# A change to a kernel

A Trainium2 kernel in raw Bass. Each change is traced through the code before it is run; then its result is given, and at the end why.

## The inputs

From the reference program:

~~~python
kernel_name = 'mk_xattn_ffn_d4_seqx_r8_5fcd25'
~~~

The reference program's inputs, by name, type and shape:

~~~text
x: float32 [8, 100, 128]
ctx_1024: float32 [8, 1444, 128]
mask_BxS2_bk0: bool [8, 1444]
mask_BxSxS2_if1: int32 [8, 100, 1444]
L0_xattn_Wq: float32 [128, 128]
L0_xattn_bq: float32 [128]
L0_xattn_Wkv: float32 [256, 128]
L0_xattn_bkv: float32 [256]
L0_xattn_gq: float32 [16, 8]
L0_xattn_gk: float32 [16, 8]
L0_xattn_Wo: float32 [128, 128]
L0_xattn_bo: float32 [128]
L0_ffn_gate_w: float32 [8, 128]
L0_ffn_w13_weight: float32 [8, 512, 128]
L0_ffn_w2_weight: float32 [8, 128, 256]
L1_xattn_Wq: float32 [128, 1024]
L1_xattn_Wk: float32 [128, 1024]
L1_xattn_Wv: float32 [128, 1024]
L1_xattn_Wo: float32 [1024, 128]
L1_ffn_Wq: float32 [128, 2560]
L1_ffn_Wkv: float32 [128, 5120]
L1_ffn_Ws: float32 [128, 40]
L1_ffn_Wd: float32 [128, 40]
L1_ffn_Wo: float32 [64, 640]
L2_xattn_Wq: float32 [128, 128]
L2_xattn_bq: float32 [128]
L2_xattn_Wk: float32 [128, 128]
L2_xattn_bk: float32 [128]
L2_xattn_Wv: float32 [128, 128]
L2_xattn_bv: float32 [128]
L2_xattn_Wo: float32 [128, 128]
L2_xattn_bo: float32 [128]
L2_ffn_gate_w: float32 [16, 128]
L2_ffn_w1: float32 [16, 128, 64]
L2_ffn_w3: float32 [16, 128, 64]
L2_ffn_w2: float32 [16, 64, 128]
L3_xattn_Wq: float32 [128, 128]
L3_xattn_bq: float32 [128]
L3_xattn_Wk: float32 [128, 128]
L3_xattn_bk: float32 [128]
L3_xattn_Wv: float32 [128, 128]
L3_xattn_bv: float32 [128]
L3_xattn_Wo: float32 [128, 128]
L3_xattn_bo: float32 [128]
L3_ffn_w_gate: float32 [128, 8]
L3_ffn_c_fc: float32 [8, 128, 384]
L3_ffn_c_proj: float32 [8, 192, 128]
~~~

## The kernel

This version passes the check below. Parts that the changes do not touch are left out, as marked.

~~~python
from contextlib import ExitStack
import concourse.bass as bass
from concourse import mybir
F32 = mybir.dt.float32
BF16 = mybir.dt.bfloat16
I32 = mybir.dt.int32
U8 = mybir.dt.uint8
ALU = mybir.AluOpType
ACT = mybir.ActivationFunctionType
AX = mybir.AxisListType.X
B = 8
T = 100
D = 128
S = 1444
H = 16
CT = 12
CW = 128
SP_ = CT * CW
NCH = 3
CH = 482
KN = NCH * CH
PAIRS = H // 2
DH = 8
GROUPS = 4
GH = H // GROUPS
GW = GH * T
VW = DH + 1
PARTS = 3
K_SEQ = (0, 1, 2, 0, 1, 0)
STACK = 6 * 16
BIAS_ROW = STACK
ROWS = BIAS_ROW + 3
PAD_ROW = 64
NEG = -float(2 ** 30)
LOWEST = -3.0e38
P_SLOTS = 8
SMALL = (0, 2, 3)
SLOTS = 4 * B
STEPS = GROUPS * CT
LEAD = 4
AHEAD = GH * NCH + LEAD
END = 1 << 30
MOE = {0: (8, 16, 8), 2: (16, 8, 4), 3: (8, 12, 6)}
CAPACITY = 512
SH, SE, SD, SK = 8, 5, 64, 3
SQ = SH * SE * SD
Z_HEADS = 5
def layer(s):
    return s // B
def elem(s):
    return s % B
KEYS_AT = {16: (15, 9, (1, 3, 5)), 17: (15, 40, (1, 7, 9)), 18: (16, 14, (1, 3, 5)), 19: (17, 0, (1, 3, 5))}
def key_lane(t):
    slot, first, _ = KEYS_AT.get(t, (t - 2, 0, None))
    return STEPS * slot + first
def key_steps(t):
    return (1, 2, 4) if t < 2 else KEYS_AT.get(t, (0, 0, (1, 4, 7)))[2]
def key_banks(t):
    return (6, 7, 6) if t < 2 else (6, 6, 6)
def norm_steps(t):
    return (14, 14, 16) if t < 2 else (16, 18, 20)
def side_at(t):
    return STEPS * (t - 1) if t else -2 * STEPS
def value_steps(t):
    return (24, 25, 26, 27) if t in (2 * B, 2 * B + 1) else (13, 16, 18, 20)
def value_banks(t):
    return (6, 7, 6, 7) if t in (2 * B, 2 * B + 1) else (6, 7, 7, 7)
def context_in(t):
    return ("ctxT_in2" if t == 2 * B + 1 else f"ctxT_in{t % 2}"), t
KEYED = [t for t in range(SLOTS) if layer(t) != 1]
def last_values(s):
    return "values", s, GROUPS - 1, CT - 1 if layer(s) == 1 else 2
UPS = {0: ((24, 6), (27, 7), (29, 6), (32, 7), (34, 6), (37, 7), (42, 7), (44, 6)),
       2: ((24, 6), (27, 7), (30, 6), (33, 7)),
       3: ((24, 6), (27, 7), (29, 6), (32, 7), (37, 6), (37, 7))}
DOWNS = {0: ((39, 6), (50, 7)), 2: ((36, 6), (39, 7), (41, 6), (44, 7)), 3: ((43, 6), (43, 7), (46, 6), (46, 7))}
HM = 6
def pieces(l, up, down):
    return sorted([(at + up, "up", i) for i, (at, _) in enumerate(UPS[l])] +
                  [(at + down, "down", k) for k, (at, _) in enumerate(DOWNS[l])])
def down_units(l):
    if l == 0:
        return [(4 * k + 3, [(e, [(2 * e, 0, 128), (2 * e + 1, 0, 128)]) for e in range(4 * k, 4 * k + 4)])
                for k in (0, 1)]
    if l == 2:
        return [(2 * k + 1, [(2 * m + s, [(m, 64 * s, 64)]) for m in range(4 * k, 4 * k + 4)])
# ... lines 87 to 93 stand in the diff
    def __init__(self, nc, ctx, known):
        self.nc, self.ctx, self.known = nc, ctx, known
        self.sems, self.count, self.mark, self.unit = {}, {}, {}, {}
        self.units = {6: 0, 7: 0}
    def sem(self, name):
        if name not in self.sems:
            self.sems[name] = self.ctx.enter_context(self.nc.semaphore(name))
        return self.sems[name]
    def result(self):
        return dict(self.mark), dict(self.unit)
    def did(self, name, *key, by=1):
        self.count[name] = self.count.get(name, 0) + by
        self.mark[(name,) + key] = self.count[name]
        return self.sem(name), by
    def seen(self, name, *key):
        return self.sem(name), self.known[0][(name,) + key] if self.known else 1
    def so_far(self, name):
        return self.sem(name), self.count[name]
    def take(self, bank, *key):
        n = self.units[bank]
        self.units[bank] = n + 1
        self.unit[key] = (bank, n + 1)
        return n
    def filled(self, *key):
        return self.sem(f"fill{self.unit[key][0]}"), 1
    def full(self, *key):
        bank, n = self.known[1][key] if self.known else (6, 1)
        return self.sem(f"fill{bank}"), n
    def emptied(self, *key):
        bank, n = self.known[1][key] if self.known else (6, 1)
        return self.sem(f"read{bank}"), 1
    def empty(self, *key):
        bank, n = self.known[1][key] if self.known else (6, 1)
        return self.sem(f"read{bank}"), n
    def bank_of(self, *key):
        return self.known[1][key][0] if self.known else 6
def lane(jobs):
    for base, job in jobs:
        for at in job:
            yield base + at
class Weave:
    def __init__(self, *lanes):
        self.lanes = [[-END, g] for g in lanes]
    def run(self, step):
        for one in self.lanes:
            while one[0] <= step:
                one[0] = next(one[1], END)
def build(nc, a, known):
    with ExitStack() as ctx:
        st = Marks(nc, ctx, known)
        did, seen, so_far = st.did, st.seen, st.so_far
        filled, full, emptied, empty = st.filled, st.full, st.emptied, st.empty
        def sb(name, shape, dt=F32):
            return ctx.enter_context(nc.sbuf_tensor(name, shape, dt))
        ident = sb("ident", [128, 128])
        identb = sb("identb", [128, 128], BF16)
        headsum = sb("headsum", [128, 128])
        expand = sb("expand", [3 * 32, 128])
        picks = sb("picks", [128, GH, VW])
        eps6 = sb("eps6", [128, 1])
        own_dims = sb("own_dims", [128, 2, 16])
        before = sb("before", [128, 128])
        earlier = sb("earlier", [128, 16, 16])
        ones = sb("ones", [128, 128])
        half_power = sb("half_power", [128, 16])
        gqk = sb("gqk", [128, 2, 128])
        pad_keys = sb("pad_keys", [128, 1])
        lift = sb("lift", [128, 2, CW], BF16)
        early = sb("early", [128, 6432])
        switch_w = sb("switch_w", [128, 2 * SQ])
        wide_w = sb("wide_w", [128, 4, 1024])
        qt_odd = sb("qt_odd", [128, H * T])
        w = {}
        for l in SMALL:
            for n, c in (("wq", 128), ("wk", 128), ("wv", H * VW), ("wo", 128),
                         ("bq", 128), ("bk", 1), ("bv", H * VW), ("bo", 128), ("gw", MOE[l][0])):
                w[n, l] = sb(f"{n}{l}", [128, c])[:, :]
        w["wa", 0], w["wb", 0] = early[:, 0:2048], early[:, 2048:4096]
        w["w2", 0] = early[:, 4096:6144].rearrange("p (m n) -> p m n", n=128)
        w["wa", 2], w["wb", 2] = wide_w[:, 0, :], wide_w[:, 1, :]
# ... lines 174 to 204 left out
        oT = sb("oT", [128, 8 * T])
        over_sums = sb("over_sums", [128, 2 * T])
# ... lines 207 to 254 left out
        bank = [ctx.enter_context(nc.psum_tensor(f"bank{i}", [128, 512], F32)) for i in range(8)]
        as_bf16 = [bank[i][:, :].bitcast(BF16) for i in range(8)]
        heads_ps = bank[5][0:T, 0:H * VW]
        wide_ps, sums_ps = bank[5][:, 0:2 * T], bank[5][:, 2 * T:4 * T]
# ... lines 259 to 270 left out
        def _(sp):
# ... lines 272 to 275 left out
            def keys_out(t):
                sp.wait_ge(*seen("k_parts", t))
                if t >= 2 and layer(t - 2) != 1:
                    for g in range(GROUPS):
# ... lines 280 to 297 left out
            def contexts():
                for t in range(2, SLOTS):
                    if t == 2 * B + 1:
                        continue
                    if layer(t - 2) == 1:
                        yield STEPS * (t - 1) + 1
                        sp.wait_ge(*seen("scores", t - 2, GROUPS - 1, CT - 1))
# ... lines 305 to 318 left out
            def key_loads():
                for t in KEYED:
                    for g in range(GROUPS):
                        yield max(out_at(t) + 1, STEPS * (t - 1) + CT * (g + 1) if t and layer(t - 1) != 1 else -END)
                        keys_in(t, g)
            def weights():
# ... lines 325 to 337 left out
                sp.wait_ge(*seen("scores", 2 * B - 1, GROUPS - 1, CT - 1))
# ... lines 339 to 359 left out
            def masks():
                for t in range(3 * B, SLOTS):
# ... lines 362 to 367 left out
            def results():
                for p in range(3 * B, SLOTS):
# ... lines 370 to 387 left out
            for j in range(-2 * STEPS, (SLOTS + 2) * STEPS):
# ... lines 389 to 391 left out
        def _(pool):
# ... lines 393 to 401 left out
            def keys(t):
# ... lines 403 to 408 left out
                for ch in range(NCH):
# ... lines 410 to 412 left out
                    ins = pool.tensor_tensor(Kp[:, 2, cols], Kf[:, cols], Kp[:, 1, cols], ALU.subtract)
# ... lines 414 to 477 left out
            def add_up(s, g, c):
# ... lines 479 to 481 left out
                if c == 0:
                    if (s, g) > (B, 1):
                        pool.wait_ge(*seen("sums", s - (g < 2), (g - 2) % GROUPS))
# ... lines 485 to 488 left out
            side = Weave(lane((STEPS * (p + 1), ffn(p)) for p in range(SLOTS)),
                         lane((side_at(t), prepare(t)) for t in range(SLOTS)),
# ... lines 491 to 493 left out
            for j in range(-2 * STEPS, (SLOTS + 2) * STEPS):
                s, k = divmod(j, STEPS)
                if 0 <= s < SLOTS and layer(s) == 1:
# ... lines 497 to 499 left out
        def _(pe):
# ... lines 501 to 587 left out
            def ffn(p):
                l = layer(p)
                if l == 1:
                    yield 8
                    ps = unit(7, "y", p)
                    pe.wait_ge(*seen("oT", p, GROUPS - 1))
                    for n in range(8):
                        mm = pe.matmul(ps[0:T, 0:D], oT[:, n * T:(n + 1) * T], w["wo", 1][:, n * 128:(n + 1) * 128],
# ... lines 596 to 762 left out
            def shift_T(t, g):
                if g == 1:
                    if t and layer(t - 1) != 1:
                        pe.wait_ge(*seen("heads_taken", t - 1))
                    elif t:
                        pe.wait_ge(*seen("oT", t - 1, GROUPS - 1))
                elif layer(t if g else t - 1) == 1 and (t, g) != (B, 0):
                    pe.wait_ge(*(seen("oT", t, g - 2) if g else seen("oT", t - 1, GROUPS - 2)))
# ... lines 771 to 782 left out
            def scores(s, g, c):
# ... lines 784 to 792 left out
                if (s, t) == (B, LIFTED[0]):
# ... lines 794 to 812 left out
            def values(s, g, u):
                pe.wait_ge(*seen("exp", s, g, 4 * u + 3))
                if u == 0:
                    if g:
                        pe.wait_ge(*seen("o_copied", s, g - 1))
                    elif s:
                        pe.wait_ge(*seen("o_copied", s - 1, GROUPS - 1))
# ... lines 820 to 832 left out
            def heads_out(s, g):
# ... lines 834 to 838 left out
                mm.then_inc(*did("heads", s, g))
            def wide_values(s, g, c):
                pe.wait_ge(*seen("exp", s, g, c))
                if c == 0:
                    if g:
                        pe.wait_ge(*seen("o_copied", s, g - 1))
                    else:
                        pe.wait_ge(*seen("o_copied", s - 1, GROUPS - 1))
# ... lines 847 to 850 left out
            def wide_sums(s, g):
                pe.wait_ge(*seen("p_added", s, g, CT - 1))
                if (s, g) != (2 * B - 1, GROUPS - 1):
                    pe.wait_ge(*(seen("shift", s, g + 1) if g < GROUPS - 1 else seen("shift", s + 1, 0)))
                for i in range(GH):
                    r = 64 * (i % 2)
                    mm = pe.matmul(sums_ps[r:r + 64, (i // 2) * T:(i // 2 + 1) * T], ones[0:CW, 0:64],
                                   accP[0:CW, g % 2, i * T:(i + 1) * T], start=True, stop=True, skip_group_check=True)
                mm.then_inc(*did("sums", s, g))
            def wide_heads(s, g):
# ... lines 861 to 866 left out
                mm.then_inc(*did("heads", s, g))
# ... lines 868 to 872 left out
            side = Weave(lane((STEPS * (p + 1), ffn(p)) for p in range(SLOTS)),
                         lane((STEPS * (p + 1), experts(p)) for p in range(SLOTS) if layer(p) != 1),
                         lane((STEPS * (p + 1), switch_out(p)) for p in range(B, 2 * B)),
                         lane((side_at(t), prepare(t)) for t in range(SLOTS)),
                         lane((key_lane(t), keys(t)) for t in KEYED),
                         lane((side_at(t), values_in(t)) for t in KEYED))
            for j in range(-2 * STEPS, (SLOTS + 2) * STEPS):
                s, k = divmod(j, STEPS)
                g, c = divmod(k, CT)
                if 0 <= s < SLOTS:
                    scores(s, g, c)
                ps_, pg = divmod(s * GROUPS + g - 1, GROUPS)
                ns, ng = divmod(s * GROUPS + g + 1, GROUPS)
                if c == 10 and 0 <= ns < SLOTS:
                    shift_T(ns, ng)
                if 0 <= s < SLOTS and layer(s) != 1 and c in (6, 10):
                    values(s, g, c // 4 - 1)
                if 0 <= ps_ < SLOTS and layer(ps_) != 1:
                    if c == 2:
                        values(ps_, pg, 2)
                    if c == 7:
                        heads_out(ps_, pg)
                if 0 <= s < SLOTS and layer(s) == 1 and c >= 5:
                    for n in {5: (0, 1), 6: (2, 3)}.get(c, (c - 3,)):
                        wide_values(s, g, n)
                if 0 <= ps_ < SLOTS and layer(ps_) == 1:
                    if c < 3:
                        wide_values(ps_, pg, c + 9)
                    if c == 4:
                        wide_sums(ps_, pg)
                    if c == 6:
                        wide_heads(ps_, pg)
                if 0 <= j + AHEAD < SLOTS * STEPS:
# ... lines 906 to 908 left out
        def _(act):
            act.preload_act_table_set("natural_log_exp_and_others")
            act.wait_ge(*seen("setup"))
            def keys(t):
# ... lines 913 to 915 left out
                for ch in range(NCH):
# ... lines 917 to 919 left out
                    if ch == 0:
                        if t == 2 * B:
                            act.wait_ge(*seen("scores", t - 2, GROUPS - 1, CT - 1))
# ... lines 923 to 937 left out
                if l == 0:
                    yield 9
                    if t > 1:
                        act.preload_act_table_set("natural_log_exp_and_others")
                    yield 11
                    act.wait_ge(*full("k_ss", t))
                    act.activation(ktmp[0:96, 0:CH], unit_ps("k_ss", t)[0:96, 0:CH], ACT.Ln, bias=eps6[0:96, 0:1],
                                   scale=1.0 / DH).then_inc(*emptied("k_ss", t))
                    act.wait_ge(*empty("k_ss", t))
                    act.activation(ktmp[0:96, 0:CH], ktmp[0:96, 0:CH], ACT.Exp, scale=-0.5).then_inc(*did("k_rms", t))
# ... lines 948 to 967 left out
            def prepare(t):
                l = layer(t)
                if l != 1:
# ... lines 971 to 979 left out
                    if t >= 2:
                        act.wait_ge(*seen("max_scores", t - 2, STEPS - 1))
                        act.wait_ge(*seen("scores", t - 2, GROUPS - 1, CT - 1))
# ... lines 983 to 991 left out
                act.activation(qTh[:, 0:400], unit_ps("qh", t, 0)[:, 0:400], ACT.Copy, scale=0.125).then_inc(*emptied("qh", t, 0))
                for half in (0, 1):
                    yield 16 + 4 * half
                    act.wait_ge(*full("qt", t, 2 * half))
                    if t == B:
                        act.wait_ge(*seen("k_parts", t - 1))
                        act.wait_ge(*seen("scores", t - 2, GROUPS - 1, CT - 1))
                        act.wait_ge(*seen("max_scores", t - 2, STEPS - 1))
                    else:
                        act.wait_ge(*seen("max_scores", t - 2, STEPS - 1))
                        act.wait_ge(*seen("scores", t - 2, GROUPS - 1, CT - 1))
# ... lines 1003 to 1007 left out
                    cols = slice(800 * half, 800 * half + 800)
                    act.activation(qtb[t % 2][:, cols], qt[t % 2][:, cols], ACT.Copy).then_inc(*did("qtb", t, half))
            def ffn(p):
                l = layer(p)
                if l == 1:
                    yield from switch(p)
                    return
                yield 12
                act.wait_ge(*full("attnT", p))
                act.activation(attnT[:, :], unit_ps("attnT", p)[:, 0:T], ACT.Copy).then_inc(*emptied("attnT", p))
                yield 28
                act.wait_ge(*seen("top", p))
                act.activation(ex[:, 0:MOE[l][0]], lg[:, 0:MOE[l][0]], ACT.Exp, bias=small[:, 0:1]).then_inc(*did("route_exp", p))
            def experts(p):
                l = layer(p)
                for at, what, i in pieces(l, 1, 1):
                    if what == "up":
                        yield at
                        act.wait_ge(*full("up", p, i))
                        if i >= HM:
                            act.wait_ge(*full("down", p, 0))
                        elif p and layer(p - 1) != 1:
                            act.wait_ge(*full("down", p - 1, len(DOWNS[layer(p - 1)]) - 1))
                        act.activation(hm[:, i % HM, :], unit_ps("up", p, i)[:, 0:2 * T], ACT.Tanh, scale=0.5
                                       ).then_inc(*did("tanh", p, i))
            def switch(p):
                yield 19
                act.wait_ge(*seen("gates_z", p))
                act.activation(ex[:, 0:80], lg[:, 0:80], ACT.Exp, scale=-1.0).then_inc(*did("gates_exp", p))
                for which, dst, at in ((0, sqT, 32), (1, skT, 37)):
                    yield at
                    act.wait_ge(*full("sT", p, which))
                    act.activation(dst, unit_ps("sT", p, which)[:, 0:400], ACT.Copy).then_inc(*emptied("sT", p, which))
                yield 42
                act.wait_ge(*seen("self_shifted", p, 1))
                act.activation(sc, sc, ACT.Exp, scale=float(SD) ** -0.5).then_inc(*did("self_exp", p))
                yield 44
                for n in (0, 1):
                    act.wait_ge(*full("pT", p, n))
                    act.activation(pT[:, n * 400:(n + 1) * 400], unit_ps("pT", p, n)[0:T, 0:400], ACT.Copy
                                   ).then_inc(*emptied("pT", p, n))
            def switch_out(p):
                yield 59
                act.wait_ge(*full("zT", p))
                act.activation(szT[:, 0:2 * T], unit_ps("zT", p)[:, 0:2 * T], ACT.Copy).then_inc(*did("zT_wide", p))
                act.activation(szT[0:64, 2 * T:3 * T], unit_ps("zT", p)[0:64, 2 * T:3 * T], ACT.Copy).then_inc(*did("zT_rest", p))
                act.wait_ge(*seen("zT_wide", p))
                act.wait_ge(*seen("zT_rest", p))
                act.sem_inc(*emptied("zT", p))
            def exps(s, g, c):
                n = (g * CT + c) % P_SLOTS
                if on_vector(s, g * CT + c):
                    act.wait_ge(*seen("shifted", s, g, c))
                    act.activation(P[0:CW, n, :], P[0:CW, n, :], ACT.Exp).then_inc(*did("exp", s, g, c))
                    return
                act.wait_ge(*seen("scores", s, g, c))
                t = STEPS * s + g * CT + c - P_SLOTS
                if t >= 0:
                    os, k = divmod(t, STEPS)
                    og, oc = divmod(k, CT)
                    if layer(os) == 1:
                        act.wait_ge(*seen("values", os, og, oc))
                        act.wait_ge(*seen("p_added", os, og, oc))
                    else:
                        act.wait_ge(*seen("values", os, og, oc // 4))
                act.activation(P[0:CW, n, :], bank[c % 2][0:CW, 0:GW], ACT.Exp).then_inc(*did("exp", s, g, c))
            def shift(t, g):
                if (t, g) == (B, 0):
                    act.wait_ge(*full("first_shift", t))
                    act.activation(shifts[:, g % 2, :], unit_ps("first_shift", t)[:, 0:GW], ACT.Copy).then_inc(*emptied("first_shift", t))
                    act.activation(lifts[STACK:STACK + 1, g % 2, :], unit_ps("first_shift", t)[STACK:STACK + 1, 0:GW], ACT.Copy
                                   ).then_inc(*did("shift", t, g))
                    act.wait_ge(*empty("first_shift", t))
                    act.sem_inc(*did("shift", t, g))
                    return
                act.wait_ge(*seen("shift_ps", t, g))
                if layer(t) == 1:
                    act.activation(shifts[:, g % 2, :], bank[5][:, 0:GW], ACT.Copy).then_inc(*did("shift", t, g))
                    act.activation(lifts[STACK:STACK + 1, g % 2, :], bank[5][STACK:STACK + 1, 0:GW], ACT.Copy
                                   ).then_inc(*did("shift", t, g))
# ... lines 1088 to 1093 stand in the diff
                else:
                    act.wait_ge(*seen("values", s, g, 2))
                if (s, g) != (0, 0):
                    act.wait_ge(*(seen("heads", s, g - 1) if g else seen("heads", s - 1, GROUPS - 1)))
                act.activation(Osb[:, :], bank[4][:, 0:GW], ACT.Copy).then_inc(*did("o_copied", s, g))
            act.wait_ge(*full("expand"))
            act.activation(expand[:, :], unit_ps("expand")[0:96, 0:128], ACT.Copy, scale=0.5).then_inc(*emptied("expand"))
            side = Weave(lane((STEPS * (p + 1), ffn(p)) for p in range(SLOTS)),
                         lane((STEPS * (p + 1), experts(p)) for p in range(SLOTS) if layer(p) != 1),
                         lane((STEPS * (p + 1), switch_out(p)) for p in range(B, 2 * B)),
                         lane((side_at(t), prepare(t)) for t in range(SLOTS)),
                         lane((key_lane(t), keys(t)) for t in KEYED),
                         lane((side_at(t), values_in(t)) for t in KEYED))
            for j in range(-2 * STEPS, (SLOTS + 2) * STEPS):
                s, k = divmod(j, STEPS)
                g, c = divmod(k, CT)
                if 0 <= s < SLOTS:
                    exps(s, g, c)
# ... lines 1112 to 1117 stand in the diff
                side.run(j)
        @block.vector
        def _(dve):
            V_ = nc.vector
            V_.memset(eps6[:, :], 1e-6).then_inc(*did("setup"))
            dve.wait_ge(*seen("first_in"))
            V_.tensor_copy(identb[:, :], ident[:, :]).then_inc(*did("setup"))
            dve.wait_ge(*seen("const_in"))
            V_.tensor_tensor(gqk[:, 0, :], gqk[:, 0, :], gqk[:, 1, :], ALU.mult).then_inc(*did("constants"))
            dve.wait_ge(*seen("mrow_in"))
            V_.tensor_scalar(mrow, mrow_in.bitcast(U8), 0.0, NEG, ALU.is_equal, ALU.mult).then_inc(*did("mrow_ready"))
            V_.tensor_scalar(pad_keys[:, :], before[:, S % CW:S % CW + 1], 1.0, -NEG, ALU.subtract, ALU.mult).then_inc(*did("constants"))
            dve.wait_ge(*so_far("constants"))
            dve.wait_ge(*seen("x_in"))
            def link(ins, order):
                ins.then_inc(*did(order))
                return so_far(order)
            def norm(n, s, X, order, at, copy):
                m = link(V_.bn_stats(bn[n][:, :], X), order)
                yield at + 0.4
                dve.wait_ge(*m)
                m = link(V_.bn_aggr(mv[n][:, :], bn[n][:, :]), order)
                yield at + 0.8
                dve.wait_ge(*m)
                V_.tensor_scalar(rstd[n][:, :], mv[n][:, 1:2], 1e-5, None, ALU.add).then_inc(*did(f"ln_var_{n}", s))
                yield at + 2.4
                dve.wait_ge(*seen(f"ln_rstd_{n}", s))
                V_.tensor_scalar(xn[n][:, :], X, mv[n][:, 0:1], rstd[n][:, 0:1], ALU.subtract, ALU.mult
                                 ).then_inc(*did(f"xn_{n}", s))
                yield copy
                dve.wait_ge(*full("xnT", n, s))
            def prepare(t):
                l = layer(t)
                X = x[:, elem(t), :]
                yield 0
                if t >= B:
                    dve.wait_ge(*seen("x_out", t - B))
                yield from norm("S", t, X, "order_S", 0, 7)
                V_.tensor_copy(xnT["S"][:, :], unit_ps("xnT", "S", t)[:, 0:T]).then_inc(*emptied("xnT", "S", t))
                if l == 1:
                    yield 12
                    dve.wait_ge(*full("qh", t, 1))
                    if t == B:
                        dve.wait_ge(*full("qs", t - 1, 1))
                    else:
                        dve.wait_ge(*full("qt", t - 1, 3))
                    V_.tensor_scalar(qTh[:, 400:800], unit_ps("qh", t, 1)[:, 0:400], 0.125, None, ALU.mult
                                     ).then_inc(*emptied("qh", t, 1))
                    for half in (0, 1):
                        yield 17 + 4 * half
                        dve.wait_ge(*full("qt", t, 2 * half + 1))
                        if t == B:
                            dve.wait_ge(*seen("k_parts", t - 1))
                        else:
                            dve.wait_ge(*seen("max_scores", t - 2, STEPS - 1))
                            if t > B + 1:
                                dve.wait_ge(*seen("scores", t - 2, GROUPS - 1, CT - 1))
                        V_.tensor_copy(of_parity(qt[t % 2], half, 1),
                                       unit_ps("qt", t, 2 * half + 1)[:, 0:400].rearrange("p (j q) -> p j q", j=4)
                                       ).then_inc(*emptied("qt", t, 2 * half + 1))
                    return
                if l == 3:
                    yield 6
                    dve.wait_ge(*seen("mask_in", t))
                    if t >= 3 * B + 2:
                        dve.wait_ge(*seen("max_chunk", t - 2, STEPS - 1))
                        dve.wait_ge(*seen("scores", t - 2, GROUPS - 1, CT - 1))
                    if t == 3 * B:
                        V_.tensor_copy(eyes[0:T, :, :], ident[0:T, 0:T].unsqueeze(1).to_broadcast([T, GH, T])).then_inc(*did("eyes"))
                    V_.tensor_scalar(absent[t % 2], mask_in, 0.0, NEG, ALU.is_equal, ALU.mult).then_inc(*did("absent", t))
                yield 10
                dve.wait_ge(*full("q", t))
                ps = unit_ps("q", t)[0:T, 0:D]
                V_.tensor_tensor(qn[:, :], ps, w["bq", l][0:T, :], ALU.add).then_inc(*emptied("q", t))
                if l == 0:
                    yield 10.2
                    dve.wait_ge(*empty("q", t))
                    m = link(V_.tensor_tensor(q2[:, :], qn[:, :], qn[:, :], ALU.mult), "order_S")
                    yield 10.6
                    dve.wait_ge(*m)
                    m = link(V_.reduce_sum(qss[:, :], q2[:, :].rearrange("p (h d) -> p h d", h=H), AX), "order_S")
# ... lines 1199 to 1203 left out
                    m = link(V_.tensor_tensor(q2[:, :].rearrange("p (h d) -> p h d", h=H),
# ... lines 1205 to 1208 left out
                    m = link(V_.tensor_tensor(qn[:, :], q2[:, :], gqk[0:T, 0, :], ALU.mult), "order_S")
# ... lines 1210 to 1216 left out
                m = link(V_.tensor_tensor(qm.rearrange("t (p e) r -> t p e r", e=2),
# ... lines 1218 to 1225 left out
                m = link(V_.tensor_tensor(qm, qm, Qz[:, :, 0, :], ALU.subtract), "order_S")
# ... lines 1227 to 1234 left out
                if t >= 2:
                    dve.wait_ge(*seen("max_scores", t - 2, STEPS - 1))
                    dve.wait_ge(*seen("scores", t - 2, GROUPS - 1, CT - 1))
# ... lines 1238 to 1249 left out
            def ranks(src, groups, n, keep, dst, cmp, order, at, step):
# ... lines 1251 to 1258 left out
                k = link(V_.tensor_tensor(eq, other, own, ALU.is_equal), order)
                yield at + 2 * step
                dve.wait_ge(*k)
                k = link(V_.tensor_tensor(eq, eq, earlier[0:T, 0:n, 0:n].unsqueeze(1).to_broadcast([T, groups, n, n]),
# ... lines 1263 to 1265 left out
                k = link(V_.tensor_tensor(cmp[:, 0, 0:m], cmp[:, 0, 0:m], cmp[:, 1, 0:m], ALU.add), order)
                yield at + 4 * step
                dve.wait_ge(*k)
                k = link(V_.reduce_sum(rank[:, 0:groups * n], cmp[:, 0, 0:m].rearrange("t (g j) -> t g j", j=n), AX), order)
                yield at + 5 * step
                dve.wait_ge(*k)
                k = link(V_.tensor_scalar(dst, rank[:, 0:groups * n], float(keep) - 0.5, None, ALU.is_lt), order)
                yield at + 6 * step
                dve.wait_ge(*k)
            def ffn(p):
# ... lines 1276 to 1292 left out
                dve.wait_ge(*seen("heads", p, GROUPS - 1))
                o3 = heads_ps.rearrange("t (h d) -> t h d", h=H)
                m = link(V_.reciprocal(rsum[:, :], o3[:, :, DH:VW].rearrange("t h d -> t (h d)")), F)
# ... lines 1296 to 1307 left out
                m = link(V_.tensor_tensor(X, X, yb[:, :], ALU.add), F)
# ... lines 1309 to 1323 left out
                m = link(V_.reduce_sum(small[:, 1:2], ex[:, 0:e], AX), F)
                yield 29.3
                dve.wait_ge(*m)
                m = link(V_.reciprocal(small[:, 2:3], small[:, 1:2]), F)
                yield 29.6
                dve.wait_ge(*m)
                m = link(V_.tensor_scalar(ex[:, 0:e], ex[:, 0:e], small[:, 2:3], None, ALU.mult), F)
                yield 29.9
                dve.wait_ge(*m)
                if l == 0:
                    m = link(V_.reduce_max(gsc[:, 0:4], ex[:, 0:8].rearrange("t (g n) -> t g n", g=4), AX), F)
# ... lines 1335 to 1337 left out
                    m = link(V_.tensor_tensor(ex[:, 0:8].rearrange("t (g n) -> t g n", g=4),
# ... lines 1339 to 1344 left out
                m = link(V_.tensor_tensor(ex[:, 0:e], ex[:, 0:e], msk[:, 0:e], ALU.mult), F)
# ... lines 1346 to 1356 left out
                else:
                    yield at + 0.4
                    dve.wait_ge(*m)
                    m = link(V_.reduce_sum(small[:, 1:2], ex[:, 0:e], AX), F)
                    yield at + 0.8
                    dve.wait_ge(*m)
                    m = link(V_.reciprocal(small[:, 2:3], small[:, 1:2]), F)
# ... lines 1364 to 1366 left out
            def experts(p):
# ... lines 1368 to 1370 left out
                for at, what, i in pieces(l, 3, 2):
                    yield at
                    if what == "up":
# ... lines 1374 to 1376 left out
                        m = link(V_.scalar_tensor_tensor(h_, h_, 1.0, ps[:, 2 * T:4 * T], ALU.add, ALU.mult), "order_G")
# ... lines 1378 to 1382 left out
                    else:
# ... lines 1384 to 1388 left out
                        for n, (e, _) in enumerate(outs):
                            ins = V_.scalar_tensor_tensor(X, ps[0:T, n * D:(n + 1) * D], comb[:, e:e + 1], X, ALU.mult, ALU.add)
                            if n < len(outs) - 1:
                                m = link(ins, "order_G")
# ... lines 1393 to 1398 left out
            def switch(p):
# ... lines 1400 to 1411 left out
                m = link(V_.tensor_scalar(ex[:, 0:80], ex[:, 0:80], 1.0, None, ALU.add), F)
                dve.wait_ge(*m)
                m = link(V_.reciprocal(ex[:, 0:80], ex[:, 0:80]), F)
                yield 20.9
                dve.wait_ge(*m)
                m = link(V_.tensor_tensor(comb[:, 0:80], ex[:, 0:80], msk[:, 0:80], ALU.mult), F)
# ... lines 1418 to 1435 left out
                for n in (0, 1):
# ... lines 1437 to 1439 left out
                    m = link(V_.reduce_max(small[:, 0:4], s3, AX), F)
# ... lines 1441 to 1443 left out
                                     ).then_inc(*emptied("self", p, n))
                    dve.wait_ge(*empty("self", p, n))
                    dve.sem_inc(*did("self_shifted", p, n))
                yield 43
                dve.wait_ge(*seen("self_exp", p))
                m = link(V_.reduce_sum(rsum[:, 0:8], sc.rearrange("t (h k) -> t h k", h=SH), AX), F)
                yield 43.4
                dve.wait_ge(*m)
                m = link(V_.reciprocal(rsum[:, 0:8], rsum[:, 0:8]), F)
                yield 46
                dve.wait_ge(*m)
                dve.wait_ge(*full("self_out", p))
                V_.tensor_tensor(so.rearrange("t (h d) -> t h d", h=SH),
                                 unit_ps("self_out", p)[0:T, :].rearrange("t (h d) -> t h d", h=SH),
                                 rsum[:, 0:8].unsqueeze(2).to_broadcast([T, SH, SD]), ALU.mult
                                 ).then_inc(*emptied("self_out", p))
                dve.wait_ge(*empty("self_out", p))
                dve.sem_inc(*did("self_normed", p))
                for h in range(Z_HEADS):
                    yield 46.3 + 0.5 * h
                    ins = V_.tensor_tensor(kept_heads[:, h * 320:(h + 1) * 320].rearrange("t (e d) -> t e d", e=SE),
                                           so[:, h * SD:(h + 1) * SD].unsqueeze(1).to_broadcast([T, SE, SD]),
                                           msk[:, 40 + 5 * h:45 + 5 * h].unsqueeze(2).to_broadcast([T, SE, SD]),
                                           ALU.mult)
                    m = link(ins, F)
                yield 49
                dve.wait_ge(*m)
                for q in (0, 1):
                    yield 50 + 2 * q
                    cols = slice(160 * q, 160 * q + 160)
                    V_.reduce_sum(sz[:, cols], kept_heads[:, 0:Z_HEADS * 320].rearrange("t (h n) -> t n h", h=Z_HEADS)[:, cols, :],
                                  AX).then_inc(*did("z_sums", p))
            def switch_out(p):
                X = x[:, elem(p), :]
                yield 57
                dve.wait_ge(*seen("z_sums", p))
                dve.wait_ge(*seen("z_part", p, SH - 1))
                V_.tensor_tensor(sz, sz, sz_part, ALU.add).then_inc(*did("switch_z", p))
                yield 61
                dve.wait_ge(*full("y1", p))
                V_.tensor_tensor(X, X, unit_ps("y1", p)[0:T, 0:D], ALU.add).then_inc(*emptied("y1", p))
                dve.wait_ge(*empty("y1", p))
                dve.sem_inc(*did("x_out", p))
            def maxima(t, n):
                g, k = divmod(n, GH * NCH)
                i, ch = divmod(k, NCH)
                l = layer(t)
                dve.wait_ge(*seen("max_scores", t, n))
                src = bank[2 + n % 2][0:T, 0:CH]
                if l == 3:
                    if n == 0:
                        dve.wait_ge(*seen("absent", t))
                    if (t, n) >= (3 * B, 2):
                        dve.wait_ge(*seen("max_chunk", t - (n < 2), (n - 2) % STEPS))
                    V_.tensor_tensor_reduce(masked[:, n % 2, :], src, absent[t % 2][:, ch * CH:(ch + 1) * CH],
                                            1.0, LOWEST, ALU.add, ALU.max, mxp[:, GH * g + i, ch:ch + 1]
                                            ).then_inc(*did("max_chunk", t, n))
                else:
                    V_.reduce_max(mxp[:, GH * g + i, ch:ch + 1], src, AX).then_inc(*did("max_chunk", t, n))
                if k == GH * NCH - 1:
                    dve.wait_ge(*seen("max_chunk", t, n))
                    V_.tensor_reduce(MZ[:, :, :, :].rearrange("t p e k -> t p (e k)")[:, 2 * g:2 * g + 2, 1:6:4],
                                     mxp[:, 4 * g:4 * g + 4, :].rearrange("t (p e) c -> t p e c", e=2), AX, ALU.max, negate=True
                                     ).then_inc(*did("maxima", t, g))
            def subtract(s, g, c):
                dve.wait_ge(*seen("scores", s, g, c))
                if c == 0 or not on_vector(s, g * CT + c - 1):
                    dve.wait_ge(*seen("shift", s, g))
                os, k = divmod(STEPS * s + g * CT + c - P_SLOTS, STEPS)
                og, oc = divmod(k, CT)
                if layer(os) == 1:
                    dve.wait_ge(*seen("values", os, og, oc))
                    dve.wait_ge(*seen("p_added", os, og, oc))
                else:
                    dve.wait_ge(*seen("values", os, og, oc // 4))
                dst = P[0:CW, (g * CT + c) % P_SLOTS, :]
                src = bank[c % 2][0:CW, 0:GW]
                if c == CT - 1:
                    V_.scalar_tensor_tensor(dst, src, pad_keys[:, 0:1], shifts[:, g % 2, :], ALU.add, ALU.add
                                            ).then_inc(*did("shifted", s, g, c))
# ... lines 1524 to 1535 stand in the diff
                         lane((STEPS * (p + 1), switch_out(p)) for p in range(B, 2 * B)),
                         lane((side_at(t), prepare(t)) for t in range(SLOTS)),
                         lane((key_lane(t), keys(t)) for t in range(B)))
            for j in range(-2 * STEPS, (SLOTS + 2) * STEPS):
                s, k = divmod(j, STEPS)
                g, c = divmod(k, CT)
                if 0 <= s < SLOTS and on_vector(s, k):
                    subtract(s, g, c)
                side.run(j)
                if 0 <= j + AHEAD < SLOTS * STEPS:
                    maxima(*divmod(j + AHEAD, STEPS))
                ps_, pg = divmod(s * GROUPS + g - 1, GROUPS)
                if c == 7 and 0 <= ps_ < SLOTS and layer(ps_) == 1:
                    wide_out(ps_, pg)
        return st.result()
def layout(i):
    import numpy as np
    f = np.float32
    r = lambda v: np.ascontiguousarray(v)
    wide = lambda v: r(np.broadcast_to(np.asarray(v)[None, :], (128, v.shape[0])))
    once_more = lambda v: r(np.concatenate([v, v[-1:]], 0))
    rows = np.minimum(np.arange(SP_), S - 1)
    ctx = np.asarray(i["ctx_1024"])[:, rows]
    a = {
        "x": once_more(i["x"]),
        "ctxT": once_more(ctx.transpose(0, 2, 1)),
        "ctxN": r(ctx.reshape(B, CT, CW, D).transpose(0, 2, 1, 3)),
        "mask": r(np.asarray(i["mask_BxSxS2_if1"])[:, :, rows]),
        "ident": np.eye(128, dtype=f),
    }
    m = np.zeros((B, 1, SP_), np.uint8)
    m[:, 0, :S] = np.asarray(i["mask_BxS2_bk0"]).view(np.uint8)
    a["mrow"] = once_more(m.view(np.int32))
    p = np.arange(128)
    a["headsum"] = (p[:, None] // DH == p[None, :] // DH).astype(f)
    picks = np.zeros((128, GH, VW), f)
    for k in range(GH):
        for d in range(VW):
            picks[p % 32 == (VW * k if k < 3 else 0) + d, k, d] = 1
    a["picks"] = picks
    own = np.zeros((128, 2, 16), f)
    own[:, 0, :DH] = own[:, 1, DH:] = DH ** -0.5
    a["own_dims"] = own
    a["before"] = (p[:, None] < p[None, :]).astype(f)
    q = np.arange(16)
    a["earlier"] = r(np.broadcast_to((q[None, :] < q[:, None]).astype(f)[None], (128, 16, 16)))
    pad = np.zeros((1, SP_), f)
    pad[:, S:] = NEG
    a["padrow_f"] = pad
    def values(v):
        v = v.reshape(v.shape[0], H, DH)
        return r(np.concatenate([v, np.zeros((v.shape[0], H, 1), f)], 2).reshape(v.shape[0], H * VW))
    def value_bias(v):
        v = v.reshape(1, H, DH)
        v = np.concatenate([v, np.ones((1, H, 1), f)], 2).reshape(H * VW)
        return wide(v)
    for l, wq, bq, wk, bk, wv, bv, wo in (
        (0, i["L0_xattn_Wq"].T, i["L0_xattn_bq"], i["L0_xattn_Wkv"][:128].T, i["L0_xattn_bkv"][:128],
         i["L0_xattn_Wkv"][128:].T, i["L0_xattn_bkv"][128:], i["L0_xattn_Wo"].T),
        (2, i["L2_xattn_Wq"], i["L2_xattn_bq"], i["L2_xattn_Wk"], i["L2_xattn_bk"],
         i["L2_xattn_Wv"], i["L2_xattn_bv"], i["L2_xattn_Wo"]),
        (3, i["L3_xattn_Wq"].T, i["L3_xattn_bq"], i["L3_xattn_Wk"].T, i["L3_xattn_bk"],
         i["L3_xattn_Wv"].T, i["L3_xattn_bv"], i["L3_xattn_Wo"].T),
    ):
        a[f"wq{l}"], a[f"wk{l}"], a[f"wo{l}"] = r(wq), r(wk), r(wo)
        a[f"wv{l}"] = values(np.asarray(wv))
        a[f"bq{l}"], a[f"bo{l}"] = wide(bq), wide(i[f"L{l}_xattn_bo"])
        a[f"bk{l}"] = r(np.asarray(bk)[:, None])
        a[f"bv{l}"] = value_bias(np.asarray(bv))
    a["gqk"] = r(np.stack([wide(i["L0_xattn_gq"].reshape(128)), wide(i["L0_xattn_gk"].reshape(128))], 1))
    def in_rows(v):
        return r(v.reshape(-1, 128, v.shape[1]).transpose(1, 0, 2))
    w13 = i["L0_ffn_w13_weight"]
    a["gw0"] = r(i["L0_ffn_gate_w"].T)
    a["wa0"] = r(w13[:, :256].reshape(-1, 128).T)
    a["wb0"] = r(w13[:, 256:].reshape(-1, 128).T)
    a["w20"] = in_rows(i["L0_ffn_w2_weight"].transpose(0, 2, 1).reshape(-1, 128))
    a["gw2"] = r(i["L2_ffn_gate_w"].T)
    a["wa2"] = r(i["L2_ffn_w1"].transpose(1, 0, 2).reshape(128, -1))
    a["wb2"] = r(i["L2_ffn_w3"].transpose(1, 0, 2).reshape(128, -1))
    a["w22"] = in_rows(i["L2_ffn_w2"].reshape(-1, 128))
    fc = i["L3_ffn_c_fc"]
    a["gw3"] = r(i["L3_ffn_w_gate"])
    a["wa3"] = r(fc[:, :, :192].transpose(1, 0, 2).reshape(128, -1))
    a["wb3"] = r(fc[:, :, 192:].transpose(1, 0, 2).reshape(128, -1))
    a["w23"] = in_rows(i["L3_ffn_c_proj"].reshape(-1, 128))
    a["wq1"] = r(i["L1_xattn_Wq"])
    a["wk1"] = r(i["L1_xattn_Wk"].T.reshape(8, 128, 128).transpose(1, 0, 2).reshape(128, 1024))
    a["wv1"] = r(i["L1_xattn_Wv"])
    a["wo1"] = r(i["L1_xattn_Wo"].reshape(8, 128, 128).transpose(1, 0, 2).reshape(128, 1024))
    a["swd"] = r(np.concatenate([i["L1_ffn_Ws"], i["L1_ffn_Wd"]], 1))
    for n, v in (("swq", i["L1_ffn_Wq"]), ("swk", i["L1_ffn_Wkv"][:, :SQ]), ("swv", i["L1_ffn_Wkv"][:, SQ:])):
        a[n] = r(v.reshape(128, SH, SE, SD).transpose(0, 2, 1, 3).reshape(128, SQ))
    wo = i["L1_ffn_Wo"].reshape(64, SE, 128).transpose(1, 0, 2).reshape(320, 128)
    wo = np.concatenate([wo, np.zeros((64, 128), f)], 0)
    a["swo"] = in_rows(wo)
# ... lines 1632 to 1649 left out
~~~

## The check

Each version is built for the chip and then run in the instruction-level simulator with its race detector on. The run must end, and the outputs must be finite and agree with the reference within bounds. A version can fail by a data race, a semaphore race, a deadlock, NaN or inf, wrong values, a read of memory that it has not written, or a refusal by the build. The simulator fills memory that was never written with NaN and refuses most reads of bytes that still belong to an earlier tile.

## Change 1, to the kernel above

~~~diff
--- before.py
+++ after.py
@@ -87,7 +87,7 @@
                 for k in (0, 1) for s in (0, 1)]
     return [(3 * k + 2, [(2 * m + s, [(3 * m + 2 * s, 0, 128), (3 * m + 1, 64 * s, 64)]) for m in (2 * k, 2 * k + 1)])
             for k in (0, 1) for s in (0, 1)]
-LIFTED = (0, 1, 2, 3, 7, 17, 18, 19, 20, 21, 31, 40, 41, 42, 43, 44, 45, 46, 47)
+LIFTED = (2, 4, 18, 20, 21, 41, 43, 45, 47)
 def on_vector(s, k):
     return layer(s) == 1 and k not in LIFTED
 class Marks:
@@ -1088,6 +1088,15 @@
                     return
                 act.activation(QS[t % 2][STACK:ROWS, 2 * g:2 * g + 2, :].rearrange("p a n -> p (a n)"), shift_small, ACT.Copy
                                ).then_inc(*did("shift", t, g))
+            def over(s, g):
+                if s == B:
+                    act.preload_act_table_set("natural_log_exp_and_others")
+                act.wait_ge(*seen("sums", s, g))
+                if (s, g) != (B, 0):
+                    act.wait_ge(*(seen("oT", s, g - 1) if g else seen("oT", s - 1, GROUPS - 1)))
+                act.activation(over_sums[:, :], sums_ps, ACT.Ln).then_inc(*did("sums_log", s, g))
+                act.wait_ge(*seen("sums_log", s, g))
+                act.activation(over_sums[:, :], over_sums[:, :], ACT.Exp, scale=-1.0).then_inc(*did("over", s, g))
             def group_out(s, g):
                 if layer(s) == 1:
                     act.wait_ge(*seen("values", s, g, CT - 1))
@@ -1112,6 +1121,8 @@
                 ps_, pg = divmod(s * GROUPS + g - 1, GROUPS)
                 if 0 <= ps_ < SLOTS and c == (3 if layer(ps_) == 1 else 4):
                     group_out(ps_, pg)
+                if c == 6 and 0 <= ps_ < SLOTS and layer(ps_) == 1:
+                    over(ps_, pg)
                 ns, ng = divmod(s * GROUPS + g + 1, GROUPS)
                 if c == 10 and 0 <= ns < SLOTS:
                     shift(ns, ng)
@@ -1524,12 +1535,10 @@
                 else:
                     V_.tensor_tensor(dst, src, shifts[:, g % 2, :], ALU.add).then_inc(*did("shifted", s, g, c))
             def wide_out(s, g):
-                dve.wait_ge(*seen("sums", s, g))
                 if g == 0 and s > B:
                     dve.wait_ge(*full("y", s - 1))
-                m = link(V_.reciprocal(over_sums[:, :], sums_ps), "order_M")
                 dve.wait_ge(*seen("heads", s, g))
-                dve.wait_ge(*m)
+                dve.wait_ge(*seen("over", s, g))
                 V_.tensor_tensor(oT[:, 2 * g * T:(2 * g + 2) * T], wide_ps, over_sums[:, :], ALU.mult).then_inc(*did("oT", s, g))
             side = Weave(lane((STEPS * (p + 1), ffn(p)) for p in range(SLOTS)),
                          lane((STEPS * (p + 1), experts(p)) for p in range(SLOTS) if layer(p) != 1),
~~~

### Trace

1. The diff, hunk by hunk.
   - `LIFTED` shrinks from 19 entries to 9, first entry 2 in place of 0. It decides which layer-1 steps use `subtract` on the vector engine.
   - New ACT function `over(s, g)`: waits `sums` and `oT`, reads `sums_ps` (bank 5, columns 200:400), writes `over_sums`, and adds semaphores `sums_log` and `over`.
   - The ACT loop calls `over(ps_, pg)` at c == 6.
   - `wide_out` loses the wait on `sums`, the reciprocal and the `order_M` wait, and gains a wait on `over`.

2. `LIFTED`, by group: group 0 has c = 2, 4; group 1 (18, 20, 21) has c = 6, 8, 9; group 2 has none; group 3 (41, 43, 45, 47) has c = 5, 7, 9, 11. Is the shift known before a newly moved step uses it? k = 0 at s = 8 is now on the vector engine. `if c == 0 or not on_vector(...)` takes the c == 0 branch and waits `shift` for (8, 0), which ACT issues at (7, 3, c = 10). At k = 3 the neighbour k-1 = 2 is lifted, so the wait recurs. Runs of vector steps inherit it from DVE program order. This closes.

3. P slots for the moved steps. At s = 8, k = 0, `divmod(384 + 0 - 8, 48)` gives os = 7, k = 40, so og = 3, oc = 4, and the wait is `values(7, 3, 1)`, which PE issues at (7, 3, c = 10). A middle trip, s = 9, k = 24, refers to k = 16 (g 1, c 4) and waits its `values` and `p_added`; PE issues that value at (9, 1, c = 7). Last, k = 46 refers to k = 38. All precede it.

4. Are `shifts` and `lifts` overwritten early? `shift(ns, ng)` runs at c = 10 and replaces the half read by group g-1. ACT's own `exps` has already waited `shifted` for vector steps and `scores` for lifted steps of that group. Group 2 having no lifted step only removes readers. Step 47 has c = 11, and 47 was lifted before too. How `scores` uses `LIFTED[0]` is in left-out lines; the test itself is written in terms of the tuple, and no printed line shows a break.

5. The new operands. ScalarE may read PSUM and write SBUF. `sums_ps` is [128, 200], and `wide_sums` writes rows 0:64 and 64:128 in two column halves of 100, so every byte is filled. `over_sums` is [128, 200] fp32. Sums are positive sums of exponentials, and exp(-ln(sum)) is the reciprocal. Padding at c = 11 only pushes terms to zero. Finite values are expected.

6. Table sets. `experts(7)` uses Tanh during s = 8, while `over` uses Ln and Exp. The Trainium skill's ScalarE page says the compiler back end places a load before each activation that needs one. The extra preload at s == B repeats for four groups and changes no data.

7. `over_sums` hazards. Ln waits `oT` of the previous group, which is the last DVE read; Exp in place waits `sums_log`; the DVE multiply waits `over`. At (8, 0) no earlier printed reader exists. From (9, 0) the wait names `oT(8, 3)`. These close.

8. Deadlock. For pg = 0 at group 1, ACT at c = 6 needs `sums(s, 0)`, issued by PE at c = 4, which needs `p_added(s, 0, 11)` and `shift(s, 1)`. ACT issued that shift at c = 10 of group 0 and `exp(s, 0, 11)` one step later. DVE at c = 7 needs `over` at c = 6 and `heads` at c = 6. For the last group (15, 3), `over` falls at s = 16, c = 6, and `sums` skips the shift wait. PE's "y" at step 8 needs `oT` from step 7. No printed cycle is found.

9. Removed wait on `sums` in DVE: `over` follows `sums`, so the multiply keeps that order. Reuse of bank 5 by `shift_T(s, g+1)` at c = 10 waits `oT` of the group just finished, which follows `over`. Data in columns 200:400 is safe from that writer.

10. Bank 5 also holds `wide_ps` in columns 0:200, on all 128 partitions. `wide_ps` is consumed after the `heads` wait; its producer appears as `if c == 6: wide_heads(ps_, pg)`. Is ACT's Ln read ordered with that PE write? ACT waits only `sums`, from c = 4, and `oT` of an older group. Its preceding `exps(s, g, 6)` waits `scores(s, g, 6)` or `shifted`; PE issues those scores before `wide_heads` in the same step. So nothing places Ln after `heads`.

11. Can `wide_heads` instead wait for Ln? Its wait lines are left out, but they are unchanged, while `sums_log` and `over` are new names. The ACT events it could wait on precede `over` in program order, such as `o_copied` at c = 3; `oT` of this group itself waits `heads`. So Ln does not precede `heads` either.

12. Did the former code leave the same pair open? The reciprocal waited explicitly for `sums`, not for `heads`. But DVE at c = 7 ran `maxima(*divmod(j + AHEAD, STEPS))` before `wide_out`, and `maxima` waits `max_scores` for j + 16. If the left-out loop lines issue `max_scores` at PE's same step, as the matching AHEAD test suggests, that follows `wide_heads` of c = 6. The skill's TensorE page says matmuls complete in program order, so the reciprocal came after `heads`. Moving the read to ACT at c = 6 drops that cover.

13. Concretely, at s = 8, group 1, c = 6: Ln reads bank 5 columns 200:400 over 128 partitions while the matmuls of `wide_heads(8, 0)` may write columns 0:200 of the same bank and quadrants. The Trainium skill's PSUM page says a ScalarE read and a TensorE write on one bank and quadrant collide even at disjoint columns. The same pair recurs for all 32 layer-1 groups.

14. Weighing. Slots, shifts, numerics and queue order close on printed waits. The unordered Ln read against `wide_heads` in bank 5 remains. No bytes overlap, and ACT's exponential at c = 6 may often delay Ln past `heads`, so a detector going by bytes or by actual overlap could stay silent. By required ordering, though, a PSUM bank conflict is the likeliest first failure.

Verdict before the run: it fails with a data race (chance of passing: 42 in 100).

### Result

The version failed with a data race.

~~~text
PsumBankConflict: PSUM bank conflict (core 0): Activation READ(bank5) and the earlier PE WRITE(bank5) both use PSUM bank 5, partitions 0-31, and nothing orders them: the earlier instruction is PE instruction #2986 and engine Activation is only synchronized with PE instructions through #2981.
Prior Instruction I-7829 :  PE Matmult out=[dt.float32@bank5_set+100:[[512, 64], [1, 100]]] in=[dt.float32@Osb_set+200:[[400, 128], [1, 100]], dt.float32@wide_w_set+2176:[[4096, 128], [1, 64]]] start_tensor_calc=True stop_tensor_calc=True tile_size=(128, 64) tile_position=(0, 0) 
Current Instruction I-22588 : ACT Activation wait:S[sums]>=1 out=[dt.float32@over_sums_set:[[200, 128], [1, 200]]] in=[dt.float32@bank5_set+200:[[512, 128], [1, 200]], 0, 1, 0] func=ActivationFunctionType.Ln  update:S[sums_log]++1
~~~

## Trying a fix

Steps 10 to 13 found this. The Ln in `over(8, 0)`, waiting `sums` >= 1, knows PE through #2981; the `wide_heads` matmul is #2986, in bank 5. `over` has to wait for `heads` of its own group before reading.

~~~diff
--- before.py
+++ after.py
@@ -1093,4 +1093,5 @@
                     act.preload_act_table_set("natural_log_exp_and_others")
                 act.wait_ge(*seen("sums", s, g))
+                act.wait_ge(*seen("heads", s, g))
                 if (s, g) != (B, 0):
                     act.wait_ge(*(seen("oT", s, g - 1) if g else seen("oT", s - 1, GROUPS - 1)))
~~~

The `heads` increment sits on the last matmul of `wide_heads`, so Ln follows every write of that group to bank 5; the next writer, `shift_T`, waits `oT`, which follows `over`. PE issues `heads` in the same step c == 6, after scores whose exponentials ACT has already issued, so no cycle is likely. The remaining risk is in what the early stop hid: the shorter `LIFTED`, left-out waits in `scores` and `wide_heads`, and the later groups. Chance of passing: 80 in 100.

The patched version passed the check.

The run confirms that waiting `heads` of the same group in `over` cures the fault and leaves no cycle or second fault in the simulator; the patched version was not run on a chip. That the end of `wide_heads` puts its increment on the last matmul is likely. The change stays whole. Given up is any overlap of the Ln with `wide_heads`. The `heads` wait in `wide_out` is now implied by `over`, but its removal was not run.

## Why change 1 failed

Rule, from the message and the page cited in step 13: engines must be ordered by bank and quadrant, not by bytes. Before the change DVE made this read after `maxima`, whose wait likely supplied the order. That page says a colliding read raises `PSUM_COLLISION` and mostly returns wrong data, so on a chip the kernel would meet the fault whenever the two accesses overlap in time.

The trace in hindsight. The forecast of the trace was right; steps 10 and 13 decided it, and the pair they name is the one reported, at its first occurrence.

Step 4 is wrong that group 2 without a lifted step only removes readers: that can hold of `lifts`, but step 31 moves to `subtract`, which is a new reader of `shifts`. The wait on `shifted` that the step names covers it.

Step 11 judged `wide_heads` without its left-out waits; the message's "nothing orders them" settles that. Step 12 still rests on the left-out issue of `max_scores`. Step 14's doubt that a checker going by bytes or actual overlap might stay silent is settled: it reported the bank. Recurrence in all 32 groups was not shown, as the failing run stopped at the first, but the patched version orders the pair in each of them.

To carry over. When a PSUM read moves to another engine or an earlier step, list every access by another engine to the same bank and quadrant, reads and disjoint columns included, and find the wait that orders each one; the old engine may have had that order only from an unrelated wait in its queue.
